# A change to a kernel

A Trainium2 kernel in raw Bass. Each change is traced through the code before it is run; then its result is given, and at the end why.

## The inputs

From the reference program:

~~~python
kernel_name = 'mk_recurrent_d2_jaxref_r8_dc5f8d'
~~~

The reference program's inputs, by name, type and shape:

~~~text
L0_attn_x: float32 [2, 1024, 128]
L0_attn_WQ: float32 [128, 128]
L0_attn_WK: float32 [128, 128]
L0_attn_WV: float32 [128, 128]
L0_attn_WO: float32 [128, 128]
L0_ffn_gate: float32 [128, 8]
L0_ffn_experts_w1: float32 [8, 128, 512]
L0_ffn_experts_w2: float32 [8, 512, 128]
L0_ffn_experts_w3: float32 [8, 128, 512]
L1_attn_W_omega: float32 [128, 128]
L1_attn_b_omega: float32 [128]
L1_attn_log_scale: float32 [128]
L1_attn_ln_gamma: float32 [512]
L1_attn_ln_beta: float32 [512]
L1_attn_W1: float32 [256, 512]
L1_attn_b1: float32 [256]
L1_attn_W2: float32 [128, 256]
L1_attn_b2: float32 [128]
L1_ffn_router_w: float32 [128, 8]
L1_ffn_w0_kernel: float32 [8, 128, 688]
L1_ffn_w1_kernel: float32 [8, 128, 688]
L1_ffn_wo_kernel: float32 [8, 688, 128]
~~~

## The kernel

This version passes the check below. Parts that the changes do not touch are left out, as marked.

~~~python
from contextlib import ExitStack
import numpy as np
import concourse.bass as bass
from concourse import mybir
ALU = mybir.AluOpType
ACT = mybir.ActivationFunctionType
F32 = mybir.dt.float32
BF16 = mybir.dt.bfloat16
I32 = mybir.dt.int32
I16 = mybir.dt.int16
AX_X = mybir.AxisListType.X
P = 128
B, S, D = 2, 1024, 128
T = B * S
NT = T // P
H, DK = 16, 8
HG = 4
NG = B * (H // HG)
QT = S // P
E = 8
# ... lines 21 to 24 left out
KR = 9 * DK
# ... lines 26 to 34 left out
SCALE = float(DK) ** -0.5
# ... lines 36 to 38 left out
TWO_PI = 2.0 * float(np.pi)
CW1 = 6.28125
CW2 = float(np.float32(TWO_PI - CW1))
CW3 = float(np.float32(TWO_PI - CW1 - CW2))
ROUND = 12582912.0
PI_DOWN = 3.1415925
HALF_PI = float(np.float32(np.pi / 2))
# ... lines 46 to 53 left out
def exp_steps(stage):
    half, kt = STAGES[stage]
    heads = [heads_of(j, 512 - max(0, P * kt - 512 * half)) for j in range(HG)]
    return [("exp", stage, h) for h in heads if h]
def max_steps(g, i):
    steps = []
    for j in range(HG):
        for half in range(2 if i >= QT // 2 else 1):
            heads = heads_of(j, min(512, (i + 1) * P - 512 * half))
            if heads:
                steps.append(("p1", g, heads, i, half))
    return steps
# ... lines 66 to 68 left out
TALL = 96
# ... lines 70 to 74 left out
OPENING, LEAD, ROW_DELAY = 22, 40, 3
def maxima_stream():
    steps, due = [], []
    def count(step):
        steps.append(step)
        for d in due:
            d[0] -= 1
        while due and due[0][0] <= 0:
            steps.append(due.pop(0)[1])
    for g in range(NG):
        for half in range(2):
            for i in MAX_TILES[half]:
                for step in max_steps(g, i):
# ... lines 88 to 94 stand in the diff
        return []
    if turn < CHOICE_STEPS:
        return [("choice",)]
    if turn == CHOICE_STEPS + 1:
        return [("counts",)]
    return [("position",)] if CHOICE_STEPS + 2 <= turn < CHOICE_STEPS + 2 + POSITION_STEPS else []
def all_plans():
    stream = maxima_stream()
# ... lines 103 to 115 stand in the diff
        plan = []
        pair = 0
        for r in range(NS):
            exps = exp_steps(r) if k < NG else []
            for i, step in enumerate(exps):
                plan.append(step)
# ... lines 122 to 127 stand in the diff
            if not exps:
                plan += value_steps(k, r)
            if r == 2 and k > 0:
                plan.append(("turn", k - 1, 1))
            if r == 6 and k < NG:
                plan.append(("turn", k, 0))
        plans[k] = plan
    return plans
# ... lines 136 to 142 left out
def build(nc, x, WQ, WK, WV, WO, gate, w1, w2, w3, WomT, b_om, log_scale, gamma, beta, W1T, b1, W2T, b2,
          router, w0k, w1k, wok, consts, pos_rows, ids, pad_rows, spread_rows, out):
# ... lines 145 to 152 left out
    with ExitStack() as ctx:
# ... lines 154 to 167 left out
        xnT = shared[:, :]
# ... lines 169 to 171 left out
        rstd = sb("rstd", [P, 4, NT])
        rt = sb("rt", [P, 11, NT, E])
        rs = sb("rs", [P, 8, NT])
# ... lines 175 to 179 left out
        gate_sb = sb("gate_sb", [P, 2, 32])
        AW, MW = 101 * 256, 66 * 256
        arena = sb("arena", [P, AW + MW])
        def region(at, words, dt=F32):
            a = arena[:, at:at + words]
            return a if dt is F32 else a.bitcast(dt)
        QK = region(0, 12288, BF16).rearrange("p (s j o t) -> p s j o t", s=3, j=HG, o=2)
# ... lines 187 to 191 left out
        spread_w = region(23808, HG * KR, BF16).rearrange("p (w j r) -> p w j r", w=2, j=HG)
        V = region(20480, NT * H * 9).rearrange("p (n h d) -> p n h d", n=NT, h=H)
        OT = region(22784, 1024)
        mrow = region(23808, 1024, BF16).rearrange("p (s t) -> p s t", s=2)
# ... lines 196 to 200 left out
        mpart = sb("mpart", [P, 32, 2])
# ... lines 202 to 241 left out
        tmpB = region(A2 + 10240, 2048)
        cosT = region(A2 + 12288, 2048)
        sinT = region(A2 + 14336, 2048)
        h1g = region(A2 + 8192, 4096).rearrange("p (o t) -> p o t", o=2)
        banks = ctx.enter_context(nc.psum_tensor("banks", [P, 8, 512], F32))
        psE = banks[:, 0:4, :].rearrange("p (s a) c -> p s (a c)", s=2)
        psM = banks[:, 4:6, :]
        psO = banks[:, 6:8, :].rearrange("p a c -> p (a c)")
# ... lines 250 to 256 stand in the diff
            sg_done hid_done w1_now w3_now y_ps y_done f_done gated ew_free om_ps om_done
            phi_ready abs_ready trig_done ctx_ready sq_done st_ps wprep cb_ps rb_diag rb_ps
            rb_sb h1_ps h1_pre h1_act h2_ps s1_done out_done dve_chain route_op gates_exp gates_d v_ones
            r_done p2_done mem_set zero_o x2_done wg_ps wg_done el_done sqrt_in sqrt_out
            y1_done disp_ps disp_sb oh_ready dest_in sin_done u1_ps g1_ps hid1_done act1_done gate_zero lt_ps lt_sb"""
        Z = {n: sem(n) for n in names.split()}
        mrow_in = [sem(f"mrow_in{i}") for i in range(2)]
        ld_x = [sem(f"ld_x{i}") for i in range(2)]
# ... lines 265 to 285 left out
        @block.sync
        def _(sp):
            for b in range(B):
                sp.dma_start(x_in[:, QT * b:QT * b + QT, :], x_t[:, QT * b:QT * b + QT, :]).then_inc(ld_x[b], 16)
            sp.dma_start(C[:, :], consts).then_inc(Z["ld_const"], 16)
            sp.dma_start(idt[:, :], ids[:, 0:2 * NT]).then_inc(Z["ld_const"], 16)
            sp.dma_start(wqkv[:, 0, :], WQ).then_inc(Z["ld_proj"], 16)
            sp.dma_start(wqkv[:, 1, :], WK).then_inc(Z["ld_proj"], 16)
# ... lines 294 to 299 stand in the diff
            def store_parts(b):
                cols = slice(b * S, (b + 1) * S)
                sp.wait_ge(Z["rem_done"], 4 * (b + 1))
                sp.dma_start(qscr[:, :, cols], parts_q[:, :, cols]).then_inc(qk_store[b], 16)
                for a in range(3):
                    sp.dma_start(kscr[:, a, :, cols], parts_k[:, :, cols]).then_inc(qk_store[b], 16)
            def load_group(g):
                b, hq = divmod(g, H // HG)
                slot = g % 3
# ... lines 309 to 312 left out
                sp.dma_start(QK[0:KR, slot, :, 1, :],
                             bass.AP(kscr.tensor, HG * hq * KR * T + b * S,
                                     [[T, KR], [KR * T, HG], [1, S]])).then_inc(slot_in[slot], 16)
                for j in range(HG):
                    sp.dma_start(QK[0:KR, slot, j, 0, :],
                                 bass.AP(qscr.tensor, (HG * hq + j) * DK * 3 * T + b * S,
                                         [[T, 3 * DK], [0, 3], [1, S]])).then_inc(slot_in[slot], 16)
            def load_block(c, j):
                sp.dma_start(xb0[:, c, :], xs0[bass.ds(j * P, P), :]).then_inc(xb_in[c], 16)
# ... lines 322 to 336 stand in the diff
                    load_group(g + 2)
                if g == 0:
                    sp.dma_start(xs0, pad_rows).then_inc(Z["pads_in"], 16)
                elif g == 1:
                    sp.dma_start(w1_sb.rearrange("p (e i) -> p e i", e=E), w1.rearrange("e h i -> h e i")).then_inc(Z["ld_moe0"], 16)
                elif g == 2:
                    sp.dma_start(w3_sb.rearrange("p (e i) -> p e i", e=E), w3.rearrange("e h i -> h e i")).then_inc(Z["ld_moe0"], 16)
                elif g == 3:
                    sp.dma_start(w2_sb.rearrange("p (e k h) -> p e k h", e=E, k=4),
                                 w2.rearrange("e (k p) h -> p e k h", p=P)).then_inc(Z["ld_moe0"], 16)
                elif g == 4:
                    sp.dma_start(dest1[0:SLOTS1, :].rearrange("(p j) o -> p (j o)", p=P), ids[:, 2 * NT:4 * NT]).then_inc(Z["pads1_in"], 16)
                elif g == 5:
                    sp.dma_start(ys[1][0:2 * T, :], pad_rows[0:2 * T, 0:D]).then_inc(Z["pads1_in"], 16)
# ... lines 351 to 355 left out
            sp.dma_start(x1, x_t).then_inc(Z["ld_posr"], 16)
            sp.dma_start(pscale, bass.AP(pos_rows.tensor, 0, [[0, P], [1, S]])).then_inc(Z["ld_L1"], 16)
            sp.dma_start(rpos, bass.AP(pos_rows.tensor, S, [[0, P], [1, S]])).then_inc(Z["ld_L1"], 16)
            sp.dma_start(iota, bass.AP(pos_rows.tensor, 2 * S, [[0, P], [1, 512]])).then_inc(Z["ld_L1"], 16)
            sp.dma_start(WomT_sb, WomT).then_inc(Z["ld_L1"], 16)
            sp.dma_start(W1g, W1T.rearrange("(c p) o -> p c o", p=P)).then_inc(Z["ld_L1"], 16)
            sp.dma_start(W2T_sb, W2T.rearrange("(c p) o -> p c o", p=P)).then_inc(Z["ld_L1"], 16)
            sp.dma_start(b2_sb, bass.AP(b2.tensor, 0, [[0, P], [1, D]])).then_inc(Z["ld_L1"], 16)
            sp.dma_start(vecs[:, 0:1], b_om.rearrange("(p o) -> p o", o=1)).then_inc(Z["ld_L1"], 16)
            sp.dma_start(vecs[:, 1:2], log_scale.rearrange("(p o) -> p o", o=1)).then_inc(Z["ld_L1"], 16)
            sp.dma_start(vecs[:, 2:6], gamma.rearrange("(c p) -> p c", p=P), allow_slow_non_contiguous=True).then_inc(Z["ld_L1"], 16)
            sp.dma_start(vecs[:, 6:10], beta.rearrange("(c p) -> p c", p=P), allow_slow_non_contiguous=True).then_inc(Z["ld_L1"], 16)
            sp.dma_start(vecs[:, 10:12], b1.rearrange("(c p) -> p c", p=P), allow_slow_non_contiguous=True).then_inc(Z["ld_L1"], 16)
# ... lines 369 to 374 left out
            for c in range(2):
                tiles = slice(8 * c, 8 * c + 8)
                sp.dma_start(ya[:, tiles, :], ys[0][c * S:(c + 1) * S, :].rearrange("(n p) d -> p n d", p=P)).then_inc(ld_y[c], 16)
                sp.dma_start(yb[:, tiles, :], ys[0][T + c * S:T + (c + 1) * S, :].rearrange("(n p) d -> p n d", p=P)).then_inc(ld_y[c], 16)
# ... lines 379 to 397 left out
            for c in range(2):
                tiles = slice(8 * c, 8 * c + 8)
                sp.dma_start(ya[:, tiles, :], ys[1][c * S:(c + 1) * S, :].rearrange("(n p) d -> p n d", p=P)).then_inc(ld_y1[c], 16)
                sp.dma_start(yb[:, tiles, :], ys[1][T + c * S:T + (c + 1) * S, :].rearrange("(n p) d -> p n d", p=P)).then_inc(ld_y1[c], 16)
# ... lines 402 to 406 left out
        def _(pool):
            pool.memset(V, 1.0).then_inc(Z["v_ones"], 1)
            pool.memset(mpart[:, :, :], -BIG).then_inc(Z["mem_set"], 1)
            pool.memset(MP, 0.0).then_inc(Z["mem_set"], 1)
            def scatter_rows():
                for a in range(2):
                    for n in range(NT):
                        pool.wait_ge(Z["e_ready"], SCATTER_AT + 4 * (NT * a + n))
                        pool.indirect_dma_start(xs0, bass.IndirectOffsetOnAxis(ap=posn[:, a, n:n + 1], axis=0),
                                                rows[a][:, n, :], None).then_inc(Z["scattered"], 16)
            def scatter_destinations():
                for a in range(2):
                    pool.wait_ge(Z["routed"], 2 + a)
                    for n in range(NT):
                        if NT * a + n >= 4:
# ... lines 422 to 435 stand in the diff
            scatter_rows()
            def scatter_results(c, j):
                pool.wait_ge(Z["y_done"], j + 1)
                pool.nop(nofuse=True)
                pool.indirect_dma_start(ys[0], bass.IndirectOffsetOnAxis(ap=yb0[:, c, ID_META:ROW].bitcast(I32), axis=0),
                                        yb0[:, c, 0:D], None).then_inc(yb_out[c], 16)
            with pool.Fori(0, NB0 // YB0) as i:
                for c in range(YB0):
                    scatter_results(c, YB0 * i + c)
            pool.wait_ge(Z["pads1_in"], 32)
            scatter_destinations()
            pool.wait_ge(Z["dest_in"], 16)
            for e in range(E):
                pool.wait_ge(Z["y1_done"], e + 1)
                for m in range(4):
                    pool.indirect_dma_start(
                        ys[1], bass.IndirectOffsetOnAxis(ap=dest[:, 4 * e + m:4 * e + m + 1], axis=0),
                        yb1[:, e % 4, m, :], None).then_inc(y1_out[e % 4], 16)
        @block.scalar
        def _(act):
            def sqrt_of(times):
                act.wait_ge(Z["sqrt_in"], times)
                act.activation(rstd[:, 1, :], rstd[:, 0, :], ACT.Sqrt).then_inc(Z["sqrt_out"], 1)
            for b in range(B):
                act.wait_ge(Z["sqrt0_in"], b + 1)
                act.activation(rstd[:, 1, QT * b:QT * b + QT], rstd[:, 0, QT * b:QT * b + QT], ACT.Sqrt).then_inc(Z["sqrt0_out"], 1)
            act.wait_ge(Z["v_ones"], 1)
            def spread_out(copy, u):
                w, half, j = u // 2 % 2, u % 2, u // 4
                act.wait_ge(Z["sel_ps"], u + 1)
                return copy(QK[0:KR, 0, j, w, 512 * half:512 * half + 512], banks[0:KR, SPREAD_BANK[u % 4], :])
            def across_copy(c):
                act.wait_ge(Z["xT_ps"], c + 1)
                act.copy(xnT[:, 512 * c:512 * c + 512], psM[:, 0, :]).then_inc(Z["xT_sb"], 1)
            across_copy(0)
            for c in range(4):
                cols = slice(512 * c, 512 * c + 512)
                for v in (2 * c, 2 * c + 1):
                    part = (parts_q, parts_k)[v % 2]
                    act.wait_ge(Z["proj_ps"], v + 1)
                    act.copy(part[:, 0, cols], psE[:, v % 2, 0:512]).then_inc(Z["p1_done"], 1)
                if c < 3:
                    across_copy(c + 1)
                for v in (2 * c, 2 * c + 1):
                    part = (parts_q, parts_k)[v % 2]
                    act.wait_ge(Z["r_done"], v + 1)
                    act.copy(part[:, 1, cols], rem[:, v % 2, :]).then_inc(Z["p2_done"], 1)
                act.wait_ge(Z["v_ps"], c + 1)
                act.copy(V[:, 4 * c:4 * c + 4, :, 0:DK],
                         psM[:, 1, :].rearrange("p (n h d) -> p n h d", n=4, h=H)).then_inc(Z["v_sb"], 1)
            for u in range(0, 4 * HG, 2):
# ... lines 487 to 492 stand in the diff
            for k in range(NG + 1):
                for step in PLANS[k]:
                    if step[0] == "exp":
                        _, stage, heads = step
                        half, kt = STAGES[stage]
                        r, n = NS * k + stage, 512 - max(0, P * kt - 512 * half)
                        act.wait_ge(Z["e_ready"], e + 1)
                        if r >= 4:
                            act.wait_ge(Z["pv_done"], r - 3)
                        act.activation(Pr[:, r % 4, heads[0]:heads[-1] + 1, 0:n],
                                       ring_e[e % 3][:, 0:len(heads) * n].rearrange("p (j c) -> p j c", j=len(heads)), ACT.Exp,
                                       scale=SCALE).then_inc(Z["e_free"], 1)
                        e += 1
                    elif step[0] == "counts":
                        act.wait_ge(Z["gates_d"], 1)
                        act.activation(rs[:, 3, :], rs[:, 2, :], ACT.Exp).then_inc(Z["gates_exp"], 1)
                    elif step[0] == "evac":
# ... lines 510 to 513 left out
                        act.copy(OT[:, 512 * half:512 * half + 512], O).then_inc(Z["o_evac"], 1)
# ... lines 515 to 525 left out
            def gather_w3(c, j):
                if not isinstance(j, int) or j >= 2:
                    act.wait_ge(Z["u_ps"], j - 1)
                act.reg_load(w3_of[c % 2], blk_e[0:1, bass.ds(j, 1)])
                e = act.snap(w3_of[c % 2], min_val=0, max_val=E - 1)
                act.copy(w_now[:, c % 2, 1, :], w3_sb[:, bass.ds(e * 512, 512)]).then_inc(Z["w3_now"], 1)
            act.wait_ge(Z["ld_moe0"], 48)
# ... lines 533 to 559 left out
            act.wait_ge(Z["ld_L1"], 16 * 12)
            act.activation(vecs[:, 12:13], vecs[:, 1:2], ACT.Exp).then_inc(Z["el_done"], 1)
            sqrt_of(1)
            for c in range(4):
                act.wait_ge(Z["xT_ps"], 5 + c)
                act.copy(xnT[:, 512 * c:512 * c + 512], psM[:, c % 2, :]).then_inc(Z["xT_sb"], 1)
# ... lines 566 to 568 left out
            act.activation(rt[:, 1, :, :], rt[:, 1, :, :], ACT.Exp).then_inc(Z["gates_exp"], 1)
# ... lines 570 to 578 left out
            for e in range(E):
                for k in range(HT):
# ... lines 581 to 596 left out
                    elif (e, k) == (7, 1):
                        act.wait_ge(Z["sum_ps"], 1)
                        act.copy(sums[:, 0, :], psO[:, 0:512]).then_inc(Z["sum_sb"], 1)
            act.wait_ge(Z["sum_ps"], 2)
            act.copy(sums[:, 1, :], psO[:, 512:1024]).then_inc(Z["sum_sb"], 1)
# ... lines 602 to 614 left out
        def _(dve):
            link = chain(dve, "dve_chain")
            def layer_norm(src, times):
# ... lines 618 to 624 left out
                for n in range(NT):
                    ins = dve.tensor_scalar(xn[:, n, :], src[:, n, :], mv[:, n, 0:1], rstd[:, 2, n:n + 1],
                                            ALU.subtract, ALU.mult)
                ins.then_inc(Z["xn_ready"], 1)
            def root(var, times):
                dve.tensor_scalar(rstd[:, 0, :], var, EPS, None, ALU.add).then_inc(Z["sqrt_in"], 1)
                dve.wait_ge(Z["sqrt_out"], times)
                refine(slice(0, NT))
            def refine(tiles):
                var, sq, inv, t = (rstd[:, i, tiles] for i in range(4))
# ... lines 635 to 643 left out
                link(dve.tensor_reduce(t2, t1, AX_X, ALU.max))
                link(dve.tensor_tensor(onehot, t1, over_experts(t2), ALU.is_equal))
            def picked(dst, onehot, values, t):
                link(dve.tensor_tensor(t, onehot, values, ALU.mult))
                link(dve.tensor_reduce(dst, t, AX_X, ALU.add))
            R = [rt[:, i, :, :] for i in range(11)]
            r_ = [rs[:, i, :] for i in range(8)]
            tileS = [C[:, C_DUMP:C_DUMP + NT], C[:, C_DUMP + NT:C_DUMP + 2 * NT]]
# ... lines 652 to 657 stand in the diff
                for n in range(QT * b, QT * b + QT):
                    ins = dve.bn_stats(stat[:, n, :], x_in[:, n, :])
                link(ins)
                for n in range(QT * b, QT * b + QT):
                    ins = dve.bn_aggr(mv[:, n, :], stat[:, n, :])
                link(ins)
                dve.tensor_scalar(rstd[:, 0, tiles], mv[:, tiles, 1], EPS, None, ALU.add).then_inc(Z["sqrt0_in"], 1)
            def normalised(b):
                tiles = slice(QT * b, QT * b + QT)
                dve.wait_ge(Z["sqrt0_out"], b + 1)
                refine(tiles)
                for n in range(QT * b, QT * b + QT):
                    ins = dve.tensor_scalar(xn[:, n, :], x_in[:, n, :], mv[:, n, 0:1], rstd[:, 2, n:n + 1],
# ... lines 671 to 674 left out
            normalised(0).then_inc(Z["half_ready"], 1)
            normalised(1).then_inc(Z["xn_ready"], 1)
            dve.wait_ge(Z["ld_const"], 32)
# ... lines 678 to 682 left out
            dve.memset(ones_b, 1.0).then_inc(Z["bc_done"], 1)
            dve.wait_ge(Z["bc_done"], 1)
            for c in range(4):
                cols = slice(512 * c, 512 * c + 512)
                for v in (2 * c, 2 * c + 1):
                    part = (parts_q, parts_k)[v % 2]
# ... lines 689 to 692 left out
                    dve.tensor_tensor(rem[:, v % 2, :], psE[:, v % 2, 0:512], part[:, 0, cols],
                                      ALU.subtract).then_inc(Z["r_done"], 1)
                for v in (2 * c, 2 * c + 1):
                    part = (parts_q, parts_k)[v % 2]
                    dve.wait_ge(Z["p2_done"], v + 1)
                    dve.wait_ge(Z["r_done"], v + 1)
                    dve.tensor_tensor(part[:, 2, cols], rem[:, v % 2, :], part[:, 1, cols],
                                      ALU.subtract).then_inc(Z["rem_done"], 1)
                if c == 1:
                    dve.wait_ge(Z["rem_done"], 4)
                    for w, part in enumerate((parts_q, parts_k)):
                        for a in range(3):
                            ins = dve.tensor_copy(stacked[32 * a:32 * a + 32, w, :], part[0:32, a, 0:S])
                    ins.then_inc(Z["stacked_done"], 1)
            for u in range(1, 4 * HG, 2):
                w, half, j = u // 2 % 2, u % 2, u // 4
                dve.wait_ge(Z["sel_ps"], u + 1)
                dve.tensor_copy(QK[0:KR, 0, j, w, 512 * half:512 * half + 512], banks[0:KR, SPREAD_BANK[u % 4], :]).then_inc(Z["sel_d"], 1)
# ... lines 711 to 786 left out
            unit = 0
            dve.wait_ge(Z["mem_set"], 2)
            def unit_ready():
                dve.wait_ge(Z["m_ready"], unit + 1)
                return ring_m[unit % 4]
            for k in range(-1, NG + 1):
                for step in PLANS[k]:
                    if step[0] == "p1":
                        _, g, heads, i, half = step
                        n = min(512, (i + 1) * P - 512 * half)
                        ps = unit_ready()
                        part = mpart[:, :, :].rearrange("p (j i) h -> p j i h", j=HG)[:, heads[0]:heads[-1] + 1, i, half]
                        if len(heads) > 1:
                            ins = dve.tensor_reduce(part, ps[:, 0:len(heads) * n].rearrange("p (j c) -> p j c", j=len(heads)), AX_X, ALU.max)
                        elif i // 4 == half:
                            ins = dve.tensor_tensor_reduce(masked[:, unit % 4, 0:n], ps[:, 0:n], tail_mask[:, 512 - n:512], 1.0, -BIG,
                                                           ALU.add, ALU.max, part)
                        else:
                            ins = dve.tensor_reduce(part, ps[:, 0:n], AX_X, ALU.max)
# ... lines 806 to 815 stand in the diff
                        next(positions)
                    elif step[0] == "counts":
                        ps = unit_ready()
                        dve.tensor_copy(R[5], ps[:, 0:128].rearrange("p (n e) -> p n e", e=E))
                        dve.tensor_copy(R[6], ps[:, 256:384].rearrange("p (n e) -> p n e", e=E)).then_inc(Z["pre_sb"], 1)
                        dve.wait_ge(Z["pre_sb"], 1)
                        dve.sem_inc(Z["m_free"], 1)
                        unit += 1
                    elif step[0] == "negmax":
                        _, g, half = step
                        tiles = slice(4 * half, 4 * half + 4)
                        mp = MP[:, g % 2, :, :].rearrange("p (j i) c -> p j i c", j=HG)[:, :, tiles, :]
                        top, low = (msm[:, i, :].rearrange("p (j i) -> p j i", j=HG)[:, :, tiles] for i in range(2))
                        dve.wait_ge(Z["m_free"], unit)
                        link(dve.tensor_reduce(top, mpart[:, :, :].rearrange("p (j i) h -> p j i h", j=HG)[:, :, tiles, :], AX_X, ALU.max))
# ... lines 831 to 834 left out
                    elif step[0] == "maxrow":
                        _, g, half = step
                        ps = unit_ready()
                        if g >= 2:
                            dve.wait_ge(mrow_in[half], 64 * (g - 1))
                        dve.tensor_copy(mrow[:, g % 2, 512 * half:512 * half + 512], ps).then_inc(Z["mrow_ready"], 1)
                        dve.wait_ge(Z["mrow_ready"], 2 * g + half + 1)
                        dve.sem_inc(Z["m_free"], 1)
                        unit += 1
                    elif step[0] == "turn":
                        _, g, half = step
                        b, hq = divmod(g, H // HG)
                        ps = unit_ready().rearrange("p (n j c) -> p n j c", n=4, j=HG)
                        dve.wait_ge(Z["m_free"], unit)
                        link(dve.reciprocal(rc[:, :, :], ps[:, :, :, DK]))
                        n0 = QT * b + 4 * half
                        dve.tensor_tensor(attn[:, n0:n0 + 4, 32 * hq:32 * hq + 32].rearrange("p n (j d) -> p n j d", j=HG),
                                          ps[:, :, :, 0:DK], rc[:, :, :].unsqueeze(3).to_broadcast([P, 4, HG, DK]),
                                          ALU.mult).then_inc(Z["m_free"], 1)
                        unit += 1
# ... lines 855 to 870 left out
            def gather_w1(c, j):
                if not isinstance(j, int) or j >= 2:
                    dve.wait_ge(Z["u_ps"], j - 1)
                dve.reg_load(w1_of[c % 2], blk_e[0:1, bass.ds(j, 1)])
                e = dve.snap(w1_of[c % 2], min_val=0, max_val=E - 1)
                dve.tensor_copy(w_now[:, c % 2, 0, :], w1_sb[:, bass.ds(e * 512, 512)]).then_inc(Z["w1_now"], 1)
            dve.wait_ge(Z["ld_moe0"], 48)
# ... lines 878 to 897 left out
            def combine(sem_, value, c):
                tiles = slice(8 * c, 8 * c + 8)
                dve.wait_ge(sem_, value)
                dve.tensor_tensor(ya[:, tiles, :], ya[:, tiles, :], yb[:, tiles, :], ALU.add).then_inc(Z["f_done"], 1)
            def finish(layer, c):
                tiles = slice(4 * c, 4 * c + 4)
# ... lines 904 to 909 left out
            dve.wait_ge(Z["ld_posr"], 16)
            for c in range(4):
                link(finish(0, c))
            dve.wait_ge(Z["scattered"], 32 * NT)
            dve.wait_ge(Z["rows_ready"], 1)
            layer_norm(x1, 1)
            dve.wait_ge(Z["el_done"], 1)
            dve.memset(vecs[:, 13:14], HALF_PI)
            link(dve.tensor_scalar(pscale, pscale, vecs[:, 12:13], None, ALU.mult))
            dve.wait_ge(Z["cb_ps"], 1)
            link(dve.tensor_tensor(vecs[:, 14:16], psO[:, 0:2], vecs[:, 10:12], ALU.add))
# ... lines 921 to 930 stand in the diff
            link(dve.tensor_reduce(r_[0], R[1], AX_X, ALU.add))
            link(dve.reciprocal(r_[1], r_[0]))
            link(dve.tensor_tensor(R[0], R[1], over_experts(r_[1]), ALU.mult))
            first_max(R[0], r_[0], R[2], R[4], r_[4])
            link(dve.tensor_tensor(R[4], R[2], R[0], ALU.mult))
            link(dve.tensor_tensor(R[1], R[0], R[4], ALU.subtract))
            first_max(R[1], r_[1], R[3], R[4], r_[4])
            dve.tensor_copy(sel_b[:, 0, :, :], R[2])
# ... lines 939 to 947 left out
            def pair(a):
                return a.rearrange("p (g i) e -> p g i e", i=2)
            for a in range(2):
                link(dve.tensor_tensor(pair(pre[a])[:, :, 1, :], pair(pre[a])[:, :, 1, :], pair(tot[a])[:, :, 0, :], ALU.add))
            link(dve.tensor_tensor(pair(R[9])[:, :, 0, :], pair(tot[0])[:, :, 0, :], pair(tot[0])[:, :, 1, :], ALU.add))
            link(dve.tensor_scalar(pair(R[9])[:, :, 0, :], pair(R[9])[:, :, 0, :], float(C1), None, ALU.min))
            slots = C[:, C_SLOT:C_SLOT + NT * E].rearrange("p (n e) -> p n e", e=E)
            for a in range(2):
                if a == 1:
                    for i in range(2):
                        link(dve.tensor_tensor(pair(pre[1])[:, :, i, :], pair(pre[1])[:, :, i, :], pair(R[9])[:, :, 0, :], ALU.add))
# ... lines 959 to 986 left out
            def summed_half(c, t, b):
                cols = slice(S * b, S * b + S)
                link(dve.tensor_tensor_scan(t[:, cols], ones_f[:, 0:1].to_broadcast([P, S]), ctxT[:, c, cols], 0.0, ALU.mult, ALU.add))
            def averaged(t):
                tv = t.rearrange("p (b t) -> p b t", b=B)
                link(dve.tensor_tensor(tv, tv, rpos.unsqueeze(1).to_broadcast([P, B, S]), ALU.mult))
            def phase_half(b):
                cols = slice(S * b, S * b + S)
                dve.wait_ge(Z["om_done"], 4)
                link(dve.tensor_tensor_scan(tmpB[:, cols], ones_f[:, 0:1].to_broadcast([P, S]), tmpA[:, cols], 0.0, ALU.mult, ALU.add))
# ... lines 997 to 1003 left out
            def recurrence(e, k):
# ... lines 1005 to 1019 left out
                elif (e, k) == (2, 3):
                    dve.wait_ge(Z["sin_done"], 1)
                    link(dve.tensor_tensor(ctxT[:, 1, :], xnT, sinT, ALU.mult))
# ... lines 1023 to 1028 left out
                elif (e, k) == (3, 3):
                    dve.wait_ge(Z["trig_done"], 1)
                    link(dve.tensor_tensor(ctxT[:, 0, :], xnT, cosT, ALU.mult))
# ... lines 1032 to 1049 left out
            def context_norm():
# ... lines 1051 to 1058 left out
                for n in range(NT):
                    ins = dve.tensor_scalar(sinT[:, P * n:P * n + P], ident, rstd[:, 2, n:n + 1], None, ALU.mult)
# ... lines 1061 to 1081 left out
            def scaled(u):
                c, o = divmod(u, 2)
                cols = slice(512 * c, 512 * c + 512)
# ... lines 1085 to 1087 left out
            def attended(c):
                dve.wait_ge(Z["h2_ps"], c + 1)
                tiles = slice(4 * c, 4 * c + 4)
# ... lines 1091 to 1093 left out
            def weighted(c):
                tiles = slice(8 * c, 8 * c + 8)
# ... lines 1096 to 1114 left out
        def _(pe):
            def across(n, dst):
                return pe.transpose(dst, xn[:, n, :], ident)
            pe.wait_ge(Z["ld_const"], 32)
            pe.wait_ge(Z["ld_proj"], 64)
            pe.wait_ge(Z["half_ready"], 1)
            def across_chunk(c):
                if c == 2:
                    pe.wait_ge(Z["xn_ready"], 1)
                for n in range(4):
                    ins = across(4 * c + n, psM[:, 0, P * n:P * n + P])
                ins.then_inc(Z["xT_ps"], 1)
            across_chunk(0)
            for c in range(4):
                cols = slice(512 * c, 512 * c + 512)
                pe.wait_ge(Z["xT_sb"], c + 1)
                for v in (2 * c, 2 * c + 1):
                    if v >= 2:
                        pe.wait_ge(Z["r_done"], v - 1)
                    pe.matmul(psE[:, v % 2, 0:512], wqkv[:, v % 2, :], xnT[:, cols], start=True, stop=True).then_inc(Z["proj_ps"], 1)
                if c < 3:
                    across_chunk(c + 1)
                if c:
                    pe.wait_ge(Z["v_sb"], c)
                for n in range(4):
# ... lines 1140 to 1149 stand in the diff
                pe.matmul(ps[:, 0:n], before_b, chosen, start=True, stop=True)
                pe.matmul(ps[:, 256:256 + n], ones_b, chosen, start=True, stop=True).then_inc(Z["pre_ps"], 1)
            pe.wait_ge(Z["ld_spread"], 16)
            pe.wait_ge(Z["stacked_done"], 1)
            for u in range(4 * HG):
                w, half, j = u // 2 % 2, u % 2, u // 4
                if 2 <= u < 4:
                    pe.wait_ge(Z["r_done"], 5 + u)
                elif u >= 4:
                    pe.wait_ge(Z["sel_d" if u % 2 else "sel_a"], u // 2 - 1)
                pe.matmul(banks[0:KR, SPREAD_BANK[u % 4], :], spread_w[0:3 * HG * DK, w, j, :],
                          stacked[0:3 * HG * DK, w, 512 * half:512 * half + 512], start=True, stop=True).then_inc(Z["sel_ps"], 1)
            pe.wait_ge(Z["v_sb"], 4)
            pe.wait_ge(Z["rem_done"], 8)
            pe.wait_ge(Z["bc_done"], 1)
            pe.wait_ge(Z["mem_set"], 2)
            pe.wait_ge(Z["sel_a"], 2 * HG)
            pe.wait_ge(Z["sel_d"], 2 * HG)
            unit = 0
            e = 0
            loaded = -1
            def unit_free():
# ... lines 1172 to 1183 stand in the diff
                        half, kt = STAGES[stage]
                        q, slot = max(P * kt, 512 * half), k % 3
                        n = 512 * half + 512 - q
                        if kt == 0 and heads[0] == 0:
                            pe.wait_ge(mrow_in[half], 64 * (k + 1))
                        if e >= 3:
                            pe.wait_ge(Z["e_free"], e - 2)
                        for at, j in enumerate(heads):
                            ins = pe.matmul(ring_e[e % 3][:, at * n:at * n + n], QK[:, slot, j, 1, P * kt:P * kt + P],
                                            QK[:, slot, j, 0, q:q + n], start=True, stop=kt // 4 != half)
                            if kt // 4 == half:
                                ins = pe.matmul(ring_e[e % 3][:, at * n:at * n + P], upper_b, ident_b, start=False, stop=True)
                        ins.then_inc(Z["e_ready"], 1)
                        e += 1
                    elif step[0] == "p1":
                        _, g, heads, i, half = step
                        slot = g % 3
                        if g > loaded:
                            if g > 0:
                                pe.wait_ge(slot_in[slot], 16 * (HG + 1) * (g // 3 + (slot > 0)))
                            loaded = g
# ... lines 1205 to 1219 stand in the diff
                        pe.wait_ge(Z["pre_ps"], 1)
                        pe.sem_inc(Z["m_ready"], 1)
                        unit += 1
                    elif step[0] == "maxrow":
                        _, g, half = step
                        pe.wait_ge(Z["mp_ready"], 2 * g + half + 1)
                        ps = unit_free()
                        for i in range(4):
                            for j in range(HG):
                                ins = pe.matmul(ps[32 * j:32 * j + 32, P * i:P * i + P],
                                                MP[:, g % 2, j * QT + 4 * half + i, :], ident_b, start=True, stop=True)
                        ins.then_inc(Z["m_ready"], 1)
                        unit += 1
                    elif step[0] == "pv":
# ... lines 1234 to 1240 left out
                        elif kt == 0:
                            pe.wait_ge(Z["zero_o"], 1)
                        for j in range(HG):
                            ins = pe.matmul(O[32 * j:32 * j + DK + 1, q:512], V[:, QT * b + kt, HG * hq + j, :],
                                            Pr[:, r % 4, j, 0:512 - q], start=(kt == 0), stop=(kt == 4 * half + 3))
                        ins.then_inc(Z["pv_done"], 1)
                    elif step[0] == "turn":
                        _, g, half = step
                        pe.wait_ge(Z["o_evac"], 2 * g + half + 1)
                        ps = unit_free()
                        for n in range(4):
                            q = P * (4 * half + n)
                            ins = pe.transpose(ps[:, P * n:P * n + P], OT[:, q:q + P], ident)
                        ins.then_inc(Z["turned"], 1)
                        pe.wait_ge(Z["turned"], 2 * g + half + 1)
                        pe.sem_inc(Z["m_ready"], 1)
                        unit += 1
            pe.wait_ge(Z["m_free"], unit)
# ... lines 1259 to 1264 left out
            def read_expert(c, j):
                pe.reg_load(expert[c % 4], blk_e[0:1, bass.ds(j, 1)])
# ... lines 1267 to 1278 left out
            def down(c, j):
# ... lines 1280 to 1283 left out
                for k in range(4):
                    ins = pe.matmul(psO[:, 512:512 + D], hT0[:, c % 2, P * k:P * k + P],
                                    w2_sb[:, bass.ds(e * 512 + k * P, P)], start=(k == 0), stop=(k == 3))
                ins.then_inc(Z["y_ps"], 1)
            pe.wait_ge(Z["ld_moe0"], 48)
# ... lines 1289 to 1321 left out
            pe.wait_ge(Z["ld_L1"], 16 * 12)
# ... lines 1323 to 1328 left out
            pe.wait_ge(Z["xn_ready"], 2)
            for c in range(4):
                if c >= 2:
                    pe.wait_ge(Z["xT_sb"], 4 + c - 1)
                for n in range(4):
                    ins = across(4 * c + n, psM[:, c % 2, P * n:P * n + P])
                ins.then_inc(Z["xT_ps"], 1)
            for c in range(4):
                pe.wait_ge(Z["xT_sb"], 5 + c)
                ins = pe.matmul(psE[32 * c:32 * c + 32, 0, 0:512], gate_sb[:, 1, :], xnT[:, 512 * c:512 * c + 512],
# ... lines 1339 to 1343 left out
            ins.then_inc(Z["lg_ps"], 1)
            counts(1, 256, psM[:, 1, :])
            pe.wait_ge(Z["ld_L1"], 16 * 12)
            for c in range(4):
                pe.matmul(psE[:, c // 2, 512 * (c % 2):512 * (c % 2) + 512], WomT_sb, xnT[:, 512 * c:512 * c + 512],
# ... lines 1349 to 1385 left out
            def moments(a, src):
# ... lines 1387 to 1391 left out
                ins.then_inc(Z["sum_ps"], 1)
# ... lines 1393 to 1402 left out
            for a in range(2):
                pe.wait_ge(Z["sum_sb"], a + 1)
# ... lines 1405 to 1445 left out
def shape_constants():
    p = np.arange(P)
    n = np.arange(NT)
    c = np.zeros((P, C_W), np.float32)
    c[:, C_ID:C_ID + P] = np.eye(P)
    c[:, C_UP:C_UP + P] = np.where(p[None, :] > p[:, None], -BIG, 0.0)
    c[:, C_LT:C_LT + P] = p[:, None] < p[None, :]
    c[:, C_SEL:C_SEL + E] = E - np.arange(E)
    c[:, C_K128:C_K128 + 16] = P * np.arange(16)
    c[:, C_BLK:C_BLK + NB0] = np.arange(NB0)
    slot = np.arange(E)[None, :] * C1 + 1 + 0 * n[:, None]
    c[:, C_SLOT:C_SLOT + NT * E] = slot.reshape(-1)[None, :]
# ... lines 1458 to 1460 left out
    c[:, C_GRP:C_GRP + NT] = (g % 2) * 2048 + g // 2 - 1.0 / 16.0
    t = np.arange(1, S + 1, dtype=np.float64)
    pos = np.stack([1.0 / np.sqrt(t), 1.0 / t, t]).astype(np.float32)
    ids = np.concatenate([n[None, :] * P + p[:, None], T + n[None, :] * P + p[:, None],
                          2 * T + p[:, None] * 2 * NT + np.arange(2 * NT)[None, :]], 1).astype(np.int32)
    spread = np.zeros((3, HG, DK, 2, HG, DK, 3, 3), np.int16)
    for j in range(HG):
        for d in range(DK):
# ... lines 1469 to 1475 stand in the diff
def kernel(**inputs):
    import numpy as _np
    import concourse.bacc as _bacc
    from concourse import mybir as _mybir
    from concourse.bass_utils import run_bass_kernel_spmd as _run
    nc = _bacc.Bacc("TRN2", target_bir_lowering=False, num_devices=1)
    arrays, args = {}, {}
# ... lines 1483 to 1491 left out
    out = nc.dram_tensor("out_0_dram", (B, S, D), _mybir.dt.float32, kind="ExternalOutput").ap()
    a = [args[n] for n in _INS]
    order = [a[0], a[1], a[2], a[3], a[4], a[5], a[6], a[7], a[8]] + a[9:]
    build(nc, *order, args["consts"], args["pos_rows"], args["ids"], args["pad_rows"], args["spread_rows"], out)
    r = _run(nc, [arrays], core_ids=[0])
    return r.results[0]["out_0_dram"]
~~~

## The check

Each version is built for the chip and then run in the instruction-level simulator with its race detector on. The run must end, and the outputs must be finite and agree with the reference within bounds. A version can fail by a data race, a semaphore race, a deadlock, NaN or inf, wrong values, a read of memory that it has not written, or a refusal by the build. The simulator fills memory that was never written with NaN and refuses most reads of bytes that still belong to an earlier tile.

## Change 1, to the kernel above

~~~diff
--- before.py
+++ after.py
@@ -88,7 +88,9 @@
                     count(step)
             steps.append(("negmax", g, half))
             due.append([ROW_DELAY, ("maxrow", g, half)])
-    return steps + [d[1] for d in due]
+    for d in due:
+        steps += [("pad",)] * d[0] + [d[1]]
+    return steps
 def routing_step(k, pair):
     turn = 12 * (k - 1) + pair // 3
     if k < 1 or pair % 3 != 1 or pair // 3 >= 12:
@@ -103,13 +105,14 @@
     place = [0, 0]
     def maxima(upto):
         part = []
-        while place[0] < len(stream) and (place[1] < upto or stream[place[0]][0] != "p1"):
+        while place[0] < len(stream) and (place[1] < upto or stream[place[0]][0] not in ("p1", "pad")):
             step = stream[place[0]]
             place[0] += 1
-            place[1] += step[0] == "p1"
-            part.append(step)
+            place[1] += step[0] in ("p1", "pad")
+            if step[0] != "pad":
+                part.append(step)
         return part
-    plans = {-1: maxima(14) + [("logits",)] + maxima(OPENING)}
+    plans = {-1: maxima(OPENING)}
     half0 = exp_units(QT // 2)
     n = 0
     for k in range(NG + 1):
@@ -122,6 +125,8 @@
                 n += 1
                 plan += maxima(OPENING + (LEAD + half0 - OPENING) * n // half0 if n < half0 else n + LEAD)
                 plan += routing_step(k, pair)
+                if k == 0 and pair % 4 == 3 and pair < 16:
+                    plan.append(("logits", pair // 4))
                 pair += 1
                 if i == (len(exps) - 1) // 2:
                     plan += value_steps(k, r)
@@ -250,7 +255,7 @@
         ring_e = [banks[:, i, :] for i in range(3)]
         ring_m = [banks[:, 3 + i, :] for i in range(4)]
         O = banks[:, 7, :]
-        names = """sum_ps sum_sb ld_const bc_done zeros_in tall_set half_ready sqrt0_in sqrt0_out ld_spread stacked_done sel_ps sel_a sel_d ld_proj ld_moe0 ld_posr ld_L1 pads_in pads1_in xn_ready xT_ps xT_sb proj_ps
+        names = """sum_ps sum_sb ld_const bc_done rows_in half_ready sqrt0_in sqrt0_out ld_spread stacked_done sel_ps sel_a sel_d ld_proj ld_moe0 ld_posr ld_L1 pads_in pads1_in xn_ready xT_ps xT_sb proj_ps
             p1_done rem_done v_ps v_sb ld_gate lg_ps lg_sb selb_ready pre_ps pre_sb routed
             m_ready m_free e_ready e_free pv_done o_evac turned mp_ready mrow_ready
             aT_ps aT_sb s_ps s_done rows_ready scattered blkpos_ready a_ps a_sb g_ps u_ps
@@ -294,6 +299,12 @@
             sp.dma_start(wqkv[:, 2, :], WV).then_inc(Z["ld_proj"], 16)
             sp.dma_start(wo_sb, WO).then_inc(Z["ld_proj"], 16)
             sp.dma_start(region(23808, HG * KR, I16)[0:3 * HG * DK, :], spread_rows[0:3 * HG * DK, :]).then_inc(Z["ld_spread"], 16)
+            fill = region(0, 12288, I16).rearrange("p (s j o t) -> p s j o t", s=3, j=HG, o=2)
+            for s in range(3):
+                for rows_at, o, value in ((slice(KR, P), 0, 0), (slice(KR, TALL), 1, 0), (slice(TALL, P), 1, 2)):
+                    sp.dma_start(fill[rows_at, s, :, o, :],
+                                 bass.AP(spread_rows.tensor, (3 * HG * DK + value) * 2 * HG * KR,
+                                         [[0, rows_at.stop - rows_at.start], [0, HG], [1, S]])).then_inc(Z["rows_in"], 16)
             sp.wait_ge(Z["gate_zero"], 1)
             sp.dma_start(gate_sb[:, 0, 0:E], gate).then_inc(Z["ld_gate"], 16)
             sp.dma_start(gate_sb[:, 1, 0:E], router).then_inc(Z["ld_gate"], 16)
@@ -322,15 +333,12 @@
             store_parts(0)
             load_group(1)
             store_parts(1)
-            zero_rows = region(0, 12288, I16).rearrange("p (s m t) -> p s m t", s=3, t=S)
-            for s in range(3):
-                sp.dma_start(zero_rows[KR:TALL, s, :, :],
-                             bass.AP(spread_rows.tensor, 3 * HG * DK * 2 * HG * KR, [[0, TALL - KR], [0, 2 * HG], [1, S]])).then_inc(Z["zeros_in"], 16)
             for g in range(NG):
-                sp.wait_ge(Z["tall_set"], 2 * min(g + 1, 3))
+                if g == 0:
+                    sp.wait_ge(Z["rows_in"], 16 * 9)
                 for half in range(2):
                     sp.wait_ge(Z["mrow_ready"], 2 * g + half + 1)
-                    for j in range(HG):
+                    for j in range(HG if g + half else 2):
                         sp.dma_start(QK[TALL:TALL + 3, g % 3, j, 0, 512 * half:512 * half + 512],
                                      mrow[32 * j:32 * j + 3, g % 2, 512 * half:512 * half + 512]).then_inc(mrow_in[half], 16)
                 if 2 <= g + 2 < NG:
@@ -422,14 +430,6 @@
                             pool.wait_ge(Z["hid1_done"], (2 * (NT * a + n) - 4) // 3)
                         pool.indirect_dma_start(dest1, bass.IndirectOffsetOnAxis(ap=posn[:, a, n:n + 1], axis=0),
                                                 idt[:, NT * a + n:NT * a + n + 1], None).then_inc(Z["scattered"], 16)
-            pool.wait_ge(Z["mem_set"], 2)
-            pool.wait_ge(Z["sel_ps"], 4 * HG)
-            for s in range(3):
-                if s:
-                    pool.wait_ge(Z["tall_set"], 2 * s)
-                pool.memset(QK[TALL:P, s, :, 1, :], 1.0).then_inc(Z["tall_set"], 1)
-                pool.wait_ge(Z["tall_set"], 2 * s + 1)
-                pool.memset(QK[TALL:P, s, :, 0, :], 0.0).then_inc(Z["tall_set"], 1)
             pool.wait_ge(Z["pads_in"], 16)
             pool.wait_ge(Z["routed"], 1)
             pool.wait_ge(Z["rows_ready"], 1)
@@ -487,6 +487,12 @@
                 spread_out(act.copy, u).then_inc(Z["sel_a"], 1)
             act.wait_ge(Z["xn_ready"], 1)
             act.copy(rows[1][:, :, 0:D], xn).then_inc(Z["rows_ready"], 1)
+            act.wait_ge(Z["sqrt0_out"], 1)
+            act.activation(rs[:, 3, 0:2], rstd[:, 1, 0:2], ACT.Exp)
+            act.wait_ge(Z["rows_in"], 16 * 9)
+            act.wait_ge(Z["mrow_ready"], 1)
+            for j in (2, 3):
+                act.dma_start(QK[TALL:TALL + 3, 0, j, 0, 0:512], mrow[32 * j:32 * j + 3, 0, 0:512]).then_inc(mrow_in[0], 16)
             act.wait_ge(qk_store[0], 64)
             act.wait_ge(qk_store[1], 64)
             e = 0
@@ -652,6 +658,7 @@
             dve.memset(gate_sb[:, :, :], 0.0).then_inc(Z["gate_zero"], 1)
             dve.memset(ones_d[:, :], 1.0 / 512.0)
             link(dve.memset(ones_f[:, :], 1.0))
+            dve.memset(O, 0.0).then_inc(Z["zero_o"], 1)
             def moments(b):
                 tiles = slice(QT * b, QT * b + QT)
                 dve.wait_ge(ld_x[b], 16)
@@ -806,10 +813,12 @@
                         ins.then_inc(Z["m_free"], 1)
                         unit += 1
                     elif step[0] == "logits":
-                        dve.wait_ge(Z["lg_ps"], 1)
-                        dve.tensor_copy(rt[:, 0, :, :], O[:, 0:NT * E].rearrange("p (n e) -> p n e", e=E)).then_inc(Z["lg_sb"], 1)
-                        dve.wait_ge(Z["lg_sb"], 1)
-                        dve.memset(O, 0.0).then_inc(Z["zero_o"], 1)
+                        c = step[1]
+                        ps = unit_ready()
+                        dve.tensor_copy(rt[:, 0, 4 * c:4 * c + 4, :], ps[:, 0:4 * E].rearrange("p (n e) -> p n e", e=E)).then_inc(Z["lg_sb"], 1)
+                        dve.wait_ge(Z["lg_sb"], c + 1)
+                        dve.sem_inc(Z["m_free"], 1)
+                        unit += 1
                     elif step[0] == "choice":
                         next(choice)
                     elif step[0] == "position":
@@ -921,10 +930,10 @@
             for c in range(4):
                 ins = dve.tensor_scalar(W1g[:, c, :], W1g[:, c, :], vecs[:, 2 + c:3 + c], None, ALU.mult)
             ins.then_inc(Z["wprep"], 1)
-            dve.wait_ge(Z["lg_ps"], 2)
+            dve.wait_ge(Z["lg_ps"], 1)
             dve.tensor_copy(R[0].rearrange("p (c n) e -> p c n e", c=4),
                             psM[:, 0, :].rearrange("p (n c r) -> p c n r", n=4, c=4)[:, :, :, 0:E]).then_inc(Z["lg_sb"], 1)
-            dve.wait_ge(Z["lg_sb"], 2)
+            dve.wait_ge(Z["lg_sb"], 5)
             link(dve.tensor_reduce(r_[0], R[0], AX_X, ALU.max))
             dve.tensor_tensor(R[1], R[0], over_experts(r_[0]), ALU.subtract).then_inc(Z["gates_d"], 1)
             dve.wait_ge(Z["gates_exp"], 2)
@@ -1140,10 +1149,6 @@
                     ins = pe.matmul(psM[:, 1, P * n:P * n + P], xnT[:, 512 * c + P * n:512 * c + P * n + P], wqkv[:, 2, :],
                                     start=True, stop=True)
                 ins.then_inc(Z["v_ps"], 1)
-            def logits(ps):
-                for n in range(NT):
-                    ins = pe.matmul(ps[:, E * n:E * n + E], xnT[:, P * n:P * n + P], gate_sb[:, 0, 0:E], start=True, stop=True)
-                ins.then_inc(Z["lg_ps"], 1)
             def counts(l, n, ps):
                 pe.wait_ge(Z["selb_ready"], l + 1)
                 chosen = sel_b[:, 0:n // 128, :, :].rearrange("p a n e -> p (a n e)")
@@ -1172,12 +1177,8 @@
                 if unit >= 4:
                     pe.wait_ge(Z["m_free"], unit - 3)
                 return ring_m[unit % 4]
+            pe.wait_ge(Z["rows_in"], 16 * 9)
             for k in range(-1, NG + 1):
-                rows_p1 = KR if k < 0 else TALL
-                if k == 0:
-                    pe.wait_ge(Z["zeros_in"], 48)
-                if 0 <= k < 3:
-                    pe.wait_ge(Z["tall_set"], 2 * k + 2)
                 for step in PLANS[k]:
                     if step[0] == "exp":
                         _, stage, heads = step
@@ -1205,15 +1206,20 @@
                         n = min(512, (i + 1) * P - 512 * half)
                         ps = unit_free()
                         for at, j in enumerate(heads):
-                            ins = pe.matmul(ps[:, at * n:at * n + n], QK[0:rows_p1, slot, j, 0, P * i:P * i + P],
-                                            QK[0:rows_p1, slot, j, 1, 512 * half:512 * half + n], start=True, stop=len(heads) == 1)
+                            ins = pe.matmul(ps[:, at * n:at * n + n], QK[0:TALL, slot, j, 0, P * i:P * i + P],
+                                            QK[0:TALL, slot, j, 1, 512 * half:512 * half + n], start=True, stop=len(heads) == 1)
                             if len(heads) > 1:
                                 ins = pe.matmul(ps[:, at * n + n - P:at * n + n], ident_b, upper_b, start=False, stop=True)
                         ins.then_inc(Z["m_ready"], 1)
                         unit += 1
                     elif step[0] == "logits":
                         pe.wait_ge(Z["ld_gate"], 32)
-                        logits(O)
+                        ps = unit_free()
+                        for n in range(4):
+                            q = P * (4 * step[1] + n)
+                            ins = pe.matmul(ps[:, E * n:E * n + E], xnT[:, q:q + P], gate_sb[:, 0, 0:E], start=True, stop=True)
+                        ins.then_inc(Z["m_ready"], 1)
+                        unit += 1
                     elif step[0] == "counts":
                         ps = unit_free()
                         counts(0, 128, ps)
@@ -1469,7 +1475,8 @@
             for a in range(3):
                 spread[a, j, d, 0, j, d, a, :] = 0x3F80
                 spread[a, j, d, 1, j, d, :, a] = 0x3F80
-    spread = np.concatenate([spread.reshape(3 * HG * DK, 2 * HG * KR), np.zeros((2, 2 * HG * KR), np.int16)])
+    spread = np.concatenate([spread.reshape(3 * HG * DK, 2 * HG * KR), np.zeros((2, 2 * HG * KR), np.int16),
+                             np.full((2, 2 * HG * KR), 0x3F80, np.int16)])
     pads = np.zeros((NB0 * P, ROW), np.float32)
     pads.view(np.int32)[:, ID_META] = 2 * T + np.arange(NB0 * P)
     return {"consts": c, "pos_rows": pos, "ids": ids, "pad_rows": pads, "spread_rows": spread}
~~~

### Trace

1. Hunks in order.
- `maxima_stream`: trailing `due` rows are preceded by `("pad",)` steps.
- `maxima`/`plans[-1]`: pads count in `place[1]` but are dropped; `("logits",)` leaves plan -1.
- Plan loop: `("logits", pair // 4)` is added in k = 0.
- Names: `zeros_in` and `tall_set` go, `rows_in` comes.
- SP: nine `fill` DMAs into QK rows 72..127 (`rows_in`); the old zero DMAs go; the first mrow transfer is cut to j = 0, 1.
- Pool: the QK memsets and their waits go.
- ACT: an early Exp into `rs[:, 3, 0:2]`, then two DMAs of mrow for j = 2, 3 (`mrow_in[0]`).
- DVE: `memset(O, 0.0)` moves to the start (`zero_o`); logits become four ring units; `lg_ps` 2 becomes 1, `lg_sb` 2 becomes 5.
- PE: `rows_in` wait, p1 always on 96 rows, logits into `ring_m`.
- `shape_constants`: two rows of 0x3F80.

2. Plan counts. With heads packed into 512 columns, as the uses `len(heads) * n` suggest (`heads_of` is left out), half 0 gives 4+4+2+1 = 11 p1 steps and half 1 gives 16+11 = 27, so 38 per group and 304 in all; exps count the same. `negmax(0,0)` follows p1 number 11 and `maxrow(0,0)` comes at 14, below OPENING = 22, so it stays in plan -1. At the end, `due` holds `[3, maxrow(7,1)]`, giving three pads and then the row. It is emitted once upto reaches 307, at n = 267. The first half-1 exp of group 7 is unit 278, so the row precedes it. The last upto is 344, so nothing is dropped.

3. Logits steps. `pair % 4 == 3 and pair < 16` gives pairs 3, 7, 11, 15 and so c = 0..3, all within the 38 pairs of k = 0. Each takes one unit on PE (`unit_free`, `m_ready`, `unit += 1`) and one on DVE (`unit_ready`, wait `lg_sb` c+1, `sem_inc m_free`, `unit += 1`). ACT has no branch for it and no unit count. The ring index therefore agrees on both engines. Four start=True matmuls share a bank at columns 0, 8, 16, 24; each clears only bits, and none accumulates, which the Trainium skill's PSUM page allows.

4. Is xnT still intact so late, since `xnT = shared[:, :]` names a shared buffer? The other views of `shared` are left out. The candidate in the printed lines is `attn`, first written by `("turn", 0, 0)` after r = 6. Exp steps per stage are 4, 4, 2, 1, 4, 4, so pair 15 lies in r = 5. PE issues the last logits matmuls before the turn transpose, and DVE waits for the turn's `m_ready` before writing attn. Even that alias is ordered.

5. Semaphore totals for logits. `lg_sb` reaches 4 through the units, then the layer-1 copy makes 5, as the new wait asks. `lg_ps` is now raised only by the layer-1 `ins.then_inc(Z["lg_ps"], 1)`, and the wait is 1. Choice steps start at k = 1 on the same DVE, after its own waits on `lg_sb`.

6. Fill operands. Rows 96, 97 of spread_rows are zeros and 98, 99 are 0x3F80 (bf16 1.0). Row width is 2*4*72 = 576, so two rows hold 1152 values, at least S = 1024. The offset `(96 + value) * 576` with value 0 or 2 lands right. Source shape [n, 4, 1024] matches `fill[rows_at, s, :, o, :]`, and both sides are I16. A repeated source is legal by the DMA page. Coverage: o = 0 rows 72..127 zero; o = 1 rows 72..95 zero and 96..127 one. This equals the old state, and rows 0..71 come from the loads or spread copies. No exp or p1 operand is left unwritten.

7. Does the early fill overwrite something alive? SP issues it with no wait, into arena words 0..12287. V starts at 20480 and spread_w at 23808, outside. Placement of `x_in`, `rem`, `stacked`, `parts` is left out. The old zero DMA on rows 72..95 came after the `rem_done` 8 wait but waited for neither the stores of `store_parts(1)` nor `sel_ps`; had `parts` or `stacked` lain there, that would already have raced. ACT's wait on `qk_store` before writing `Pr` suggests that `parts` lies under Pr instead. For `x_in`, `rem` and `wqkv` the printed lines decide nothing. This remains a residual risk, not a finding.

8. Order after the fill. SP waits `rows_in` 144 before its g = 0 row transfers, ACT waits 144 before its own, and PE waits 144 before the whole loop. Nine DMAs give exactly 144, so no partial count passes. No wait precedes the fills on SP, so they cannot be stuck behind `gate_zero`.

9. Can `mrow_in[0]` 64 be met by other increments, now that two queues feed it? Group 0 half 0 gives 32 from SP and 32 from ACT. Group 1 half 0 adds 64 on SP after `mrow_ready` 3, which needs `maxrow(1,0)` at p1 count 52, after n = 12. PE reaches the first exp at k = 0 before that and stops at `wait_ge(mrow_in[half], 64 * (k + 1))`. So group 1's transfers cannot be issued until all four of group 0 have landed. DVE's g = 2 wait of 64 is covered by the same chain. Half 1 is SP only, four transfers each.

10. Does ACT's wait on `mrow_ready` 1 close a cycle? That row needs PE's 14 p1 units, DVE's negmax and the maxrow, all in plan -1 where no exp occurs. ACT's spread copies and V copies precede the wait, so `sel_a` and `v_sb` are already raised. No cycle appears in the printed lines. mrow shares words with spread_w, but DVE has waited for `sel_ps` 16 before its unit loop.

11. The early Exp reads `rstd[:, 1, 0:2]`, written by the b = 0 Sqrt and covered by `sqrt0_out` 1. The value is finite. It writes `rs[:, 3, 0:2]`; the later full write is ACT's own, and DVE's choice work comes at k = 1, behind ACT's exps through `e_free` and PE. The body of `refine` is left out, but it names slot 1 as `sq`, an input.

12. `memset(O, 0.0)` is now before everything. Who writes bank 7 before PV? psM is banks 4 and 5, and projections use banks 0 and 2. SPREAD_BANK is left out; were bank 7 in it, rows 0..71 would hold finite values, PE writes would follow `half_ready` on the same DVE queue, and `sel_a`/`sel_d` close the reads before PV. The stale rows would fall outside the columns 0..8 taken from each 32-row block by `ps[:, :, :, 0:DK]` and `DK`. Zeroed or finite, the result is unaffected. PE still waits `zero_o` in the pv branch.

13. Pool's removed waits: `mem_set` is its own increment, and DVE and PE still wait for 2. `sel_ps` guarded only the removed memsets. p1 on 96 rows adds zero products in rows 72..95 from the fill, so maxima are unchanged. The ACT row writes hit rows 96..98, which p1 does not read.

14. No fault follows from the printed lines. The riskiest new access is the fill into QK rows 72..127 while the prologue runs. Its consumers are closed by `pe.wait_ge(Z["rows_in"], 16 * 9)`, but an unseen alias in the arena could still turn it into a race. The split row transfer is closed by PE's wait on `mrow_in[0]`. The forecast is a pass.

Verdict before the run: it passes the check (chance of passing: 75 in 100).

### Result

The version passed the check.

## Why change 1 passed

A near version failed with a data race:

~~~text
RaceCondition: Single-core race (core 0)
WRITE(mpart) without proper synchronization with prior op READ(mpart) which is Activation instruction #36, but this WRITE is only synchronized with Activation instructions through #34.
Prior Instruction I-887 : ACT Activation wait:S[mem_set]>=1 out=[dt.float32@rs_set+48:[[128, 128], [1, 2]]] in=[dt.float32@mpart_set:[[64, 128], [1, 2]], 0, 1, 0] func=ActivationFunctionType.Exp 
Current Instruction I-2396 : DVE TensorReduce wait:S[m_ready]>=5 out=[dt.float32@mpart_set:[[64, 128], [16, 4]]] in=[dt.float32@banks_set+1536:[[4096, 128], [128, 4], [1, 128]]] op=AluOpType.max axis=AxisListType.X  update:S[m_free]++1
~~~

From that version to this one:

~~~diff
--- before.py
+++ after.py
@@ -488,6 +488,6 @@
             act.wait_ge(Z["xn_ready"], 1)
             act.copy(rows[1][:, :, 0:D], xn).then_inc(Z["rows_ready"], 1)
-            act.wait_ge(Z["mem_set"], 1)
-            act.activation(rs[:, 3, 0:2], mpart[:, 0, :], ACT.Exp)
+            act.wait_ge(Z["sqrt0_out"], 1)
+            act.activation(rs[:, 3, 0:2], rstd[:, 1, 0:2], ACT.Exp)
             act.wait_ge(Z["rows_in"], 16 * 9)
             act.wait_ge(Z["mrow_ready"], 1)
~~~

The easiest place to break is the added early `act.activation(rs[:, 3, 0:2], ..., ACT.Exp)`. Its result is scratch, so its input must be a buffer that no other engine overwrites without an order.

The near version read `mpart[:, 0, :]` after `mem_set` >= 1, which covers only Pool's fill. The message names the pair: that read, I-887, and DVE's reduce I-2396, which waits `m_ready` >= 5 and writes `mpart` from offset 0 with step 16 over four heads, so it includes j = 0, i = 0. PE raises `m_ready` after its matmuls, which do not depend on this Exp. DVE was synchronized with Activation only through #34, and the read is #36.

This version reads `rstd[:, 1, 0:2]`. ACT's own Sqrt writes it, and `act.wait_ge(Z["sqrt0_out"], 1)` waits for that write. The next printed overwrite of those columns is `sqrt_of(1)`, also on ACT, whose queue the Trainium skill's PSUM page describes as strict FIFO. DVE's `refine` takes slot 1 as `sq`; its body is left out, and the run reported no race there.

The deciding rule comes from the message: a write needs synchronization with the earlier read by another engine. In this version the next printed overwrite is on the reader's own queue and comes behind ACT's wait on `sqrt_in`, which DVE raises after its own waits on later ACT instructions, such as `dve.wait_ge(Z["s_done"], 4)`.

On a chip. No chip run of this version is shown, and a pass in the simulator leaves that open.

The trace in hindsight. The forecast was right. Step 11 decided the risky place: it closed the Exp's read by `sqrt0_out` and saw that slot 1 is "an input" of `refine`. It did not mention the later overwrite by `sqrt_of(1)`, and step 14 ranked the QK fill as riskier.



Recounted: 11 + 27 = 38 p1 steps a group, 304 + 3 pads = 307, reached at n = 267, and 278 is the first half-1 exp of group 7. Steps 2 and 4 rest on the left-out `STAGES` and `heads_of`, step 7 on the arena layout and left-out lines of `load_group`, step 11 on `refine`, and step 12 on SPREAD_BANK. The simulator pass shows no race from the fill or the moved `memset(O, 0.0)` in that run.

To carry over. When a dummy activation is added, check who next overwrites the buffer it reads, not only who wrote it: a wait on the writer does not hold back another engine's later write.
